# A change to a kernel

A Trainium2 kernel in raw Bass. Each change is traced through the code before it is run; then its result is given, and at the end why.

## The inputs

From the reference program:

~~~python
kernel_name = 'mk_vit_tower_postln_d1_tok_img768_r4_0e045a'
~~~

The reference program's inputs, by name, type and shape:

~~~text
x: float32 [64, 3, 224, 224]
L0_tok_W: float32 [192, 768]
L0_attn_log_slope: float32 [12]
L0_attn_Wq: float32 [192, 192]
L0_attn_Wk: float32 [192, 192]
L0_attn_Wv: float32 [192, 192]
L0_attn_Wo: float32 [192, 192]
L0_attn_Wg1: float32 [192, 16]
L0_attn_Wg2: float32 [16, 192]
L0_attn_ln_w: float32 [192]
L0_attn_ln_b: float32 [192]
L0_ffn_slots: float32 [64, 192]
L0_ffn_scale: float32 [64]
L0_ffn_fc1_weight: float32 [64, 192, 768]
L0_ffn_fc1_bias: float32 [64, 768]
L0_ffn_fc2_weight: float32 [64, 768, 192]
L0_ffn_fc2_bias: float32 [64, 192]
L0_ffn_norm_weight: float32 [192]
~~~

## The kernel

This version passes the check below. Parts that the changes do not touch are left out, as marked.

~~~python
from contextlib import ExitStack
import concourse.bass as bass
from concourse import mybir
F32 = mybir.dt.float32
F32R = mybir.dt.float32r
ALU = mybir.AluOpType
ACT = mybir.ActivationFunctionType
AX = mybir.AxisListType.X
NB, C_IN, IMG, PATCH = 64, 3, 224, 16
GRID = IMG // PATCH
TOK = GRID * GRID
T = TOK // 2
PT = 2 * TOK
NP = NB // 2
D = 192
KP = PATCH * PATCH * C_IN // 128
G = D // 2
H = 12
HD = D // H
HA = 8
HB = H - HA
DA, DB = HA * HD, HB * HD
# ... lines 23 to 28 left out
S = 64
# ... lines 30 to 50 left out
LG_AT = 2 * D
def vit_tower(nc, xT, W, Wq, Wk, Wv, Wo, Wg1, Wg2, log_slope, row_slope, ln_w, ln_b, slots, scale, fc1, fc1b, fc2, fc2b,
# ... lines 53 to 58 left out
    with ExitStack() as ctx:
        def sb(name, shape):
            return ctx.enter_context(nc.sbuf_tensor(name, shape, F32))
        def sb_r(name, shape):
            return ctx.enter_context(nc.sbuf_tensor(name, shape, F32R))
        def sem(name):
            return ctx.enter_context(nc.semaphore(name))
        ps = ctx.enter_context(nc.psum_tensor("ps", [128, 8, BANK], F32))
# ... lines 67 to 69 left out
        ident = sb("ident", [128, 128])
# ... lines 71 to 74 left out
        def placer(at):
            at = [at]
            def place(name, shape, dtype=F32):
                size = 4
# ... lines 79 to 93 left out
        kA, kB = place("kA", [128, PT]), place("kB", [128, TOK])
# ... lines 95 to 131 left out
        hb = sb("hb", [T, 4, D])
        t2 = sb("t2", [T, 4, D])
        gn = sb("gn", [T, 4, D])
        h2 = sb("h2", [T, 4, D])
        xn = sb("xn", [T, 4, D])
        tokT = sb("tokT", [G, 2, PT])
        slT = sb("slT", [G, 2, S])
# ... lines 139 to 143 left out
        lnw, lnb, nw = sb("lnw", [T, D]), sb("lnb", [T, D]), sb("nw", [T, D])
        slst = sb("slst", [S, 4])
        st1, mv1 = sb("st1", [T, 4, 6]), sb("mv1", [T, 4, 2])
        st2, mv2 = sb("st2", [T, 4, 6]), sb("mv2", [T, 4, 2])
# ... lines 148 to 159 stand in the diff
        cst = sb("cst", [128, TOK])
        st3, mv3 = sb("st3", [T, DEEP, 4, 6]), sb("mv3", [T, DEEP, 4, 2])
        rstd3, nb3 = sb("rstd3", [T, DEEP, 4]), sb("nb3", [T, DEEP, 4])
# ... lines 163 to 175 left out
        kt_mm, kts_rdy, s_mm, s_sb = sem("kt_mm"), sem("kts_rdy"), sem("s_mm"), sem("s_sb")
        w_split, tables = sem("w_split"), sem("tables")
        zh_rdy, zl_rdy = sem("zh_rdy"), sem("zl_rdy")
        g_mm, g_sb = sem("g_mm"), sem("g_sb")
        q_mm, q_sb = sem("q_mm"), sem("q_sb")
# ... lines 181 to 183 left out
        val_mm, pv_mm, og_sb = sem("val_mm"), sem("pv_mm"), sem("og_sb")
# ... lines 185 to 187 left out
        t1_rdy, t2_rdy = sem("t1_rdy"), sem("t2_rdy")
        mv2_rdy, ra_rdy = sem("mv2_rdy"), sem("ra_rdy")
        ve1_rdy, ve2_rdy, ve4_rdy, nrb_rdy = sem("ve1_rdy"), sem("ve2_rdy"), sem("ve4_rdy"), sem("nrb_rdy")
# ... lines 191 to 199 stand in the diff
        dt_mm, DT_sb = sem("dt_mm"), sem("DT_sb")
        y_mm, y_sb, yT_mm, yT_sb = sem("y_mm"), sem("y_sb"), sem("yT_mm"), sem("yT_sb")
        cb_mm, cb_sb, comb_stored = sem("cb_mm"), sem("cb_sb"), sem("comb_stored")
# ... lines 203 to 229 left out
        def phase3(eng, step):
            for n in range(DEEP):
                step(n, n, 0)
# ... lines 233 to 238 stand in the diff
        @block.sync
        def _(sp):
# ... lines 241 to 253 left out
            for at in (D, D + ZL):
                sp.dma_start(wqst[:, :, at:at + RANK], Wg1).then_inc(qk_loaded, 16)
# ... lines 256 to 264 left out
            def store_comb(j):
                sp.wait_ge(cb_sb, j + 1)
                sp.dma_start(comb_dram[j], cst[:, :]).then_inc(comb_stored, 16)
# ... lines 268 to 323 left out
            def load_y2(u0, u1, p0, p1, there):
                for a in range(2):
                    rows = slice(64 * a + 2 * u0, 64 * a + 2 * u1)
# ... lines 327 to 346 left out
        def _(pool):
# ... lines 348 to 359 left out
            pool.affine_select(out=mask[:, :], in_=mask[:, :], compare_op=ALU.is_ge, fill=0.0, base=0,
                               pattern=[[-HD, HA]], channel_multiplier=1).then_inc(mask_st, 1)
            pool.wait_ge(mask_st, 2)
            pool.affine_select(out=mask[:, :], in_=mask[:, :], compare_op=ALU.is_ge, fill=0.0, base=HD - 1,
                               pattern=[[HD, HA]], channel_multiplier=-1).then_inc(mask_st, 1)
# ... lines 365 to 380 left out
            def slot_norms():
                pool.wait_ge(sl_st, 1)
                pool.tensor_tensor(slst[:, 1:2], slst[:, 0:1], expo[0:S, 1, 0:1], ALU.pow).then_inc(sl_st, 1)
                pool.wait_ge(sl_st, 2)
                pool.tensor_scalar(slst[:, 1:2], slst[:, 1:2], EPS, None, ALU.max).then_inc(sl_st, 1)
            def step(i, c, d, e, f, more):
                low_h(i, 0)
                if at_start(i):
                    causal_decays()
# ... lines 390 to 401 stand in the diff
                qa = qA[:, :, :].rearrange("p b (a c m) -> p b a c m", a=2, c=2)[:, :, :, 1]
                pool.tensor_tensor(qd[:, 0:2], qa[:, 0], qa[:, 1], ALU.add).then_inc(qs_rdy, 1)
                pool.wait_ge(q_sb, 2 * i + 2)
                pool.tensor_tensor(qd[:, 2], qB[:, 0, T:TOK], qB[:, 1, T:TOK], ALU.add).then_inc(qs_rdy, 1)
                pool.wait_ge(qs_rdy, 2 * i + 1)
                pool.tensor_tensor(qd[:, 0:2], qd[:, 0:2], qdec[:, 0].unsqueeze(1).to_broadcast([128, 2, T]),
                                   ALU.mult).then_inc(qd_rdy, 1)
                pool.wait_ge(qs_rdy, 2 * i + 2)
                pool.tensor_tensor(qd[:, 2], qd[:, 2], qdec[:, 1], ALU.mult).then_inc(qd_rdy, 1)
# ... lines 411 to 421 left out
            def inverse_norms(j):
                pool.wait_ge(nrm_rdy, j + 1)
                pool.tensor_tensor(invn[:, :], nrm[:, :], expo[0:T, 0], ALU.pow).then_inc(invn_rdy, 1)
# ... lines 425 to 430 left out
            def token_scales(j):
                pool.wait_ge(mv2_rdy, 4 * j + 4)
                pool.tensor_tensor(ve2[:, 0], mv2[:, :, 1], expo[0:T, 3], ALU.add).then_inc(ve2_rdy, 1)
                pool.tensor_scalar(ve2[:, 1], mv2[:, :, 1], 1.0 + EPS, EPS * EPS, ALU.mult, ALU.add)\
                    .then_inc(ve2_rdy, 1)
                pool.wait_ge(ve2_rdy, 2 * j + 2)
                if not (isinstance(j, int) and j == 0):
# ... lines 438 to 450 stand in the diff
                if not (isinstance(j, int) and j == 0):
                    pool.wait_ge(cb_mm, j)
                pool.tensor_tensor(Cn[:, :, :], Ec[:, :, :], crec[:, :].unsqueeze(2).to_broadcast([T, 4, S]),
                                   ALU.mult).then_inc(Cn_rdy, 1)
            phase1(pool, step)
            one, last = NP - 2, NP - 1
# ... lines 457 to 467 stand in the diff
            def slot_step(u, n, v):
                if not (isinstance(u, int) and u < 2):
# ... lines 470 to 481 left out
            def bias(p, n):
# ... lines 483 to 498 left out
        def _(act):
            act.wait_ge(slopes_loaded, 32)
            act.wait_ge(dist_st, 4)
            def decays(heads):
                for h in heads:
                    c = h if h < HA else HA + h
                    act.activation(dec[:, h, :], dist[:, :], ACT.Exp, scale=slope[:, c:c + 1]).then_inc(dec_exp, 1)
            def round_x(i, k):
                act.wait_ge(x_loaded, 16 * i + 16)
                c = slice(k * KP // 2, (k + 1) * KP // 2)
                act.activation(xh[:, c], x_sb[:, c], ACT.Copy).then_inc(xh_rdy, 1)
# ... lines 510 to 513 left out
            act.activation(kdec[:, :], slope[:, :], ACT.Exp, scale=left[:, 0:1]).then_inc(tables, 1)
            for g in range(2):
                act.activation(qdec[:, g], steps[:, :], ACT.Exp, scale=rslope[:, g:g + 1]).then_inc(tables, 1)
            act.wait_ge(parity_rdy, 2)
            act.wait_ge(zeroed, 2)
            def use_table(func):
                act.activation(warm[:, 1:2], warm[:, 0:1], func)
            def step(i, c, d, e, f, more):
                if c:
                    for g, n in enumerate((slice(0, PT), slice(PT, COLS))):
                        act.wait_ge(og_sb, 2 * i - 1 + g)
                        act.activation(ogh[:, n], og[:, n], ACT.Copy).then_inc(ogh_rdy, 1)
                if d:
                    second_norm(i - 2)
# ... lines 528 to 541 stand in the diff
                act.activation(kA[:, :], ps[:, K_AT[0], 0:PT], ACT.Silu).then_inc(k_sb, 1)
                act.wait_ge(q_mm, 2 * i + 1)
                act.activation(qA[:, 0], ps[:, Q_AT[0], 0:PT], ACT.Silu, scale=parity[:, 0:1])
                act.activation(qA[:, 1], ps[:, Q_AT[0], 0:PT], ACT.Silu, scale=parity[:, 1:2]).then_inc(q_sb, 1)
                turned_v(i, 0)
                act.wait_ge(q_mm, 2 * i + 2)
                act.activation(zs[0:GZ, :], ps[DB:DB + GZ, Q_AT[1], 0:PT], ACT.Copy).then_inc(zh_rdy, 1)
# ... lines 549 to 554 left out
                for a in range(2):
                    for b in range(2):
                        last = act.activation(qB[DB * a:DB * a + DB, b],
# ... lines 558 to 567 stand in the diff
                act.activation(gt[:, 0:PT], ps[:, 0, 0:PT], ACT.Tanh, scale=0.5).then_inc(g_sb, 1)
                act.wait_ge(g_mm, 2 * i + 2)
                for a in range(2):
# ... lines 571 to 583 stand in the diff
                src = ps[0:T, V_AT[a], 0:2 * D].rearrange("p (j q d) -> p j q d", q=2, d=HD)
                act.activation(dst[:, :, 0:4:3, :], src, ACT.Silu).then_inc(v_sb, 1)
            def squares(j):
                for t in range(4):
                    act.wait_ge(gn_rdy, 4 * j + t + 1)
                    act.activation(ysq[:, t], gn[0:T, t], ACT.Square, accum_out=ss[:, t:t + 1]).then_inc(ss_rdy, 1)
            def second_norm(j):
# ... lines 591 to 593 left out
                for t in range(4):
                    act.activation(h2[0:T, t], t2[0:T, t], ACT.Identity, scale=ra[:, 0, t:t + 1],
                                   bias=mur[:, t:t + 1]).then_inc(h2_rdy, 1)
            def turned_h(i):
                act.wait_ge(hT_mm, 2 * i + 1)
                act.activation(hT[:, 0], ps[:, 0, 0:PT], ACT.Copy).then_inc(hT_sb, 1)
                act.wait_ge(hT_sb, i + 1)
# ... lines 601 to 655 stand in the diff
                    .then_inc(gelu_rdy, 1)
                if not (isinstance(u, int) and u == 0):
# ... lines 658 to 663 left out
            def out_step(p, n, w):
# ... lines 665 to 668 left out
                for t in range(4):
                    act.activation(o_sb[:, n, t], res[:, n, t], ACT.Identity,
                                   bias=nb3[:, n, t:t + 1], scale=rstd3[:, n, t:t + 1]).then_inc(o_rdy, 1)
# ... lines 672 to 675 left out
        def _(dve):
            dve.memset(ident[:, :], 0.0).then_inc(ident_st, 1)
# ... lines 678 to 685 left out
            dve.tensor_copy(zs[:, :].rearrange("p (a n) -> p a n", a=2), vpad[0:ZK, 0:2, 0:TOK]).then_inc(zeroed, 1)
            dve.wait_ge(mask_st, 3)
            for b in range(2):
                dve.reduce_sum(parity[:, b:b + 1], mask[:, b:HA:2], AX).then_inc(parity_rdy, 1)
            dve.wait_ge(ident_st, 2)
            dve.tensor_tensor(pick[:, :], ident[:, 0:S], ident[:, S:128], ALU.add).then_inc(pick_sum, 1)
# ... lines 692 to 746 left out
            def first_norm(j, x):
# ... lines 748 to 754 left out
                for t in tiles(x):
                    dve.scalar_tensor_tensor(t2[0:T, t], product_of(t), mv1[:, t, 0:1], lnw[:, :],
                                             ALU.subtract, ALU.mult).then_inc(t1_rdy, 1)
            def residual(j, x):
                dve.wait_ge(rstd1_rdy, 2 * j + x + 1)
                for a, t in enumerate(tiles(x)):
                    dve.wait_ge(t1_rdy, 4 * j + 2 * x + a + 1)
                    dve.scalar_tensor_tensor(t2[0:T, t], t2[0:T, t], rstd1[:, t:t + 1], hb[0:T, t],
                                             ALU.mult, ALU.add).then_inc(t2_rdy, 1)
# ... lines 764 to 770 left out
            def tokens(j):
# ... lines 772 to 778 stand in the diff
                                             ALU.subtract, ALU.mult).then_inc(gn_rdy, 1)
            def token_norms(j):
                dve.wait_ge(ss_rdy, 4 * j + 4)
                dve.wait_ge(ra_rdy, j + 1)
                dve.tensor_tensor(nra[:, :], ss[:, :], amp, ALU.mult).then_inc(nra_rdy, 1)
                dve.wait_ge(nra_rdy, j + 1)
                dve.tensor_tensor(nrb[:, :], nra[:, :], amp, ALU.mult).then_inc(nrb_rdy, 1)
                dve.wait_ge(nrb_rdy, j + 1)
                dve.tensor_scalar(nrm[:, :], nrb[:, :], EPS * EPS, None, ALU.max).then_inc(nrm_rdy, 1)
# ... lines 788 to 796 stand in the diff
                    dve.tensor_tensor(hT[64 * x:64 * x + 64, 1], ps[0:64, 1, 0:PT], kA[0:64, :],
# ... lines 798 to 808 left out
            def gated(i, g):
                c = slice(0, PT) if g == 0 else slice(PT, COLS)
                dve.wait_ge(pv_mm, 2 * i + g + 1)
# ... lines 812 to 833 stand in the diff
            def token_sums(j):
                dve.wait_ge(Ec_rdy, j + 1)
                dve.reduce_sum(csum[:, :], Ec[:, :, :], AX).then_inc(csum_rdy, 1)
                dve.wait_ge(csum_rdy, j + 1)
                dve.reciprocal(crec[:, :], csum[:, :]).then_inc(crec_rdy, 1)
            def step(i, c, d, e, f, more):
# ... lines 840 to 846 left out
                if isinstance(i, int) and i == 1:
                    slots_kept()
                if d:
# ... lines 850 to 870 stand in the diff
                if c:
# ... lines 872 to 881 left out
                    dve.wait_ge(tables, 3)
# ... lines 883 to 913 stand in the diff
            mean_shifts(one)
# ... lines 915 to 942 stand in the diff
                dve.wait_ge(tr_mm, u + 1)
                dve.tensor_copy(hgT[:, :, :].rearrange("p (x j) b -> p x (j b)", x=2), ps[:, 2:4, 0:FH])\
                    .then_inc(hgT_rdy, 1)
                if not (isinstance(u, int) and u < Y2):
# ... lines 947 to 967 left out
            def shift(p, n):
                dve.wait_ge(rstd3_rdy, p + 1)
                dve.scalar_tensor_tensor(nb3[:, n], mv3[:, n, :, 0], -1.0, rstd3[:, n],
                                         ALU.mult, ALU.mult).then_inc(nb3_rdy, 1)
# ... lines 972 to 974 left out
        def _(pe):
            pe.wait_ge(ident_st, 2)
            def idle_products(bank, count):
                for _ in range(count):
                    pe.matmul(ps[:, bank, 0:128], ident[:, :], ident[:, :], start=True, stop=True)
            def product(out, hi, lo, x_hi, x_lo, start, stop):
                pe.matmul(out, hi, x_lo, start=start, stop=False)
                pe.matmul(out, lo, x_hi, start=False, stop=False)
# ... lines 983 to 989 stand in the diff
                        if bank == Q_AT[1]:
# ... lines 991 to 996 stand in the diff
                    for w, h in ((hi, hTl), (lo, hTh), (hi, hTh)):
                        for g, (bank, m) in enumerate(zip(banks, groups)):
                            rows = slice(64 * g, 64 * g + 64)
                            last = w is hi and h is hTh
                            mm = pe.matmul(ps[0:m.stop - m.start, bank, 0:PT], w[rows, 1, m], h[rows, 1],
                                           start=False, stop=last)
                            if last:
                                mm.then_inc(done, 1)
# ... lines 1005 to 1011 left out
            def gate(i):
                pe.wait_ge(q_sb, 2 * i + 2)
                pe.wait_ge(zl_rdy, i + 1)
                pe.matmul(ps[:, 0, 0:PT], gw[:, 0:DA], zs[:, :], start=True, stop=True).then_inc(g_mm, 1)
                pe.matmul(ps[0:DB, 1, 0:PT], gw[:, DA:D], zs[:, :], start=True, stop=True).then_inc(g_mm, 1)
# ... lines 1017 to 1022 left out
            def project_out(j, x):
# ... lines 1024 to 1030 left out
                for o, w in ((ogh, wol), (ogl, woh), (ogh, woh)):
                    for a in range(2):
                        rows = slice(DB * a, DB * a + DB)
                        mm = pe.matmul(ps[0:T, SC_AT + 2 * x + a, 0:D], o[rows, n], w[rows, 1],
                                       start=False, stop=(o is ogh and w is woh))
                mm.then_inc(wo_mm, 1)
# ... lines 1037 to 1044 stand in the diff
                            pe.wait_ge(xl0_rdy, k - KP // 2 + 1)
                        else:
                            pe.wait_ge(xl_rdy, KP * i + k + 1)
                        mm = product(ps[:, 0, 0:PT], wh[:, k], wl[:, k], xh[:, k], xl[:, k], k == 0, k == KP - 1)
# ... lines 1049 to 1052 left out
            def scores(i, k, c):
                if k == 0:
                    pe.wait_ge(k_sb, 2 * i + 1)
                    pe.wait_ge(q_sb, 2 * i + 1)
# ... lines 1057 to 1059 left out
                for mt in range(2):
                    n = slice(k * TOK + mt * T, k * TOK + mt * T + T) if k < 2 else slice(mt * T, mt * T + T)
                    for r in range(4):
                        rows = slice(32 * r, 32 * r + 32)
                        keys, queries = (kA, qA) if k < 2 else (kB, qB)
                        mm = pe.matmul(ps[0:T, SC_AT + r, mt * TOK:(mt + 1) * TOK].rearrange("p (b n) -> p b n", b=2),
                                       keys[rows, n], queries[rows, :, n], start=True, stop=True)
                mm.then_inc(sc_mm, 1)
# ... lines 1068 to 1075 stand in the diff
                    for r in range(4):
                        a, pair = (x, r) if x < 2 else (r // 2, HA // 2 + r % 2)
                        v = vpad[:, 2 * a].rearrange("p (j q d) -> p j q d", q=4, d=HD)
                        mm = pe.matmul(ps[32 * r:32 * r + 32, 7, 2 * HD * x:2 * HD * x + 2 * HD]
# ... lines 1080 to 1083 left out
            def values(i, k):
                if k == 0:
                    pe.wait_ge(kts_rdy, i + 1)
# ... lines 1087 to 1089 left out
                for mt in range(2):
                    for odd in range(2):
                        for r in range(4):
                            a, h = (k, 2 * r + odd) if k < 2 else (r // 2, HA + 2 * (r % 2) + odd)
                            at = (a * TOK if k < 2 else 0) + mt * T
# ... lines 1095 to 1102 left out
            def carried(i, g):
                for x in ((0, 1), (2,))[g]:
                    for r in range(4):
                        rows, at = slice(32 * r, 32 * r + 32), (x * TOK if x < 2 else 0) + T
                        mm = pe.matmul(ps[rows, 6 + g, at:at + T], state[rows, x], qd[rows, x],
                                       start=False, stop=(x > 0))
                mm.then_inc(pv_mm, 1)
            def slot_inputs_turned(j, bank, at):
                pe.wait_ge(y_sb, j + 1)
                pe.transpose(ps[:, bank, at:at + 2 * S], ysb[:, 0:128], ident[:, :])
                for odd in range(2):
                    mm = pe.matmul(ps[64 * odd:64 * odd + 64, bank, at + 2 * S:at + 3 * S], ysb[:, 128:D],
                                   ident[:, odd:128:2], start=True, stop=True)
                mm.then_inc(yT_mm, 1)
# ... lines 1117 to 1156 stand in the diff
                    pe.wait_ge(hT_sb, i + 1)
                    for t in range(4):
                        at = (t % 2) * D
                        mm = pe.transpose(ps[0:T, 6 + t // 2, at:at + 128], hT[:, 0, t * T:(t + 1) * T], ident[:, :])
                    mm.then_inc(ht_mm, 1)
                else:
                    pe.wait_ge(hx_rdy, 2 * i + 2)
                    for mt in range(2):
                        for a in range(2):
                            rows, at, n = slice(64 * a, 64 * a + 64), mt * D + 128, (2 * a + mt) * T
                            mm = pe.matmul(ps[0:T, 6 + a, at:at + 64], hT[rows, 1, n:n + T],
                                           ident[rows, rows], start=True, stop=True)
            def step(i, c, d, e, f, more):
                embed(i, 0, c, e)
                if isinstance(i, int) and i == 1:
# ... lines 1172 to 1189 stand in the diff
                    pe.wait_ge(w_split, 12)
                rows_of_v(i, 0)
                rows_of_v(i, 1)
                h_turned(i, 0)
# ... lines 1194 to 1269 stand in the diff
            def fc2_pair(u, n):
                pe.wait_ge(hgT_rdy, u + 1)
                if not (isinstance(u, int) and u < 2):
                    pe.wait_ge(y2st_rdy, u - 1)
                for k in range(FJ):
                    for s in range(2):
                        at = 64 * half_of(s, k // 3)
# ... lines 1277 to 1279 left out
            def slot_step(u, n, v):
# ... lines 1281 to 1290 left out
                for x in range(2):
                    f = slice(x * FH, (x + 1) * FH)
# ... lines 1293 to 1298 stand in the diff
                        at, half = 64 * half_of(s, x), slice(64 * s, 64 * s + 64)
                        mm = pe.matmul(ps[at:at + 64, x, 0:FH], yT1[half, u], w1v[n][half, 2, f],
# ... lines 1301 to 1328 left out
def kernel(**inputs):
# ... lines 1330 to 1334 left out
    def rows(w):
# ... lines 1336 to 1370 left out
~~~

## The check

Each version is built for the chip and then run in the instruction-level simulator with its race detector on. The run must end, and the outputs must be finite and agree with the reference within bounds. A version can fail by a data race, a semaphore race, a deadlock, NaN or inf, wrong values, a read of memory that it has not written, or a refusal by the build. The simulator fills memory that was never written with NaN and refuses most reads of bytes that still belong to an earlier tile.

## Change 1, to the kernel above

~~~diff
--- before.py
+++ after.py
@@ -148,12 +148,13 @@
         rstd1, ve1, ve2, ra = sb("rstd1", [T, 4]), sb("ve1", [T, 4]), sb("ve2", [T, 2, 4]), sb("ra", [T, 2, 4])
         rstd2, amp, mur = ra[:, 0], ra[:, 1], sb("mur", [T, 4])
         ss, nra, nrb, nrm, invn, cosc = (sb(n, [T, 4]) for n in ("ss", "nra", "nrb", "nrm", "invn", "cosc"))
+        size, size_last = sb("size", [T, 4]), sb("size_last", [T, 4])
         expo = sb("expo", [128, 4, 4])
         ve = sb("ve", [128, DEEP, 4])
         Es = sb("Es", [128, TOK])
         lneg, lsum, lrec = (sb(n, [128, 1]) for n in ("lneg", "lsum", "lrec"))
         DT = sb("DT", [T, 2, 128])
-        Lt, Lc, Ec, Cn = (sb(n, [T, 4, S]) for n in ("Lt", "Lc", "Ec", "Cn"))
+        Lc, Ec, Cn = (sb(n, [T, 4, S]) for n in ("Lc", "Ec", "Cn"))
         cmx, csum, crec = (sb(n, [T, 4]) for n in ("cmx", "csum", "crec"))
         ysb, ysq = sb("ysb", [128, D]), sb("ysq", [T, 4, D])
         warm = sb("warm", [1, 2])
@@ -191,9 +192,10 @@
         mur_rdy = sem("mur_rdy")
         h2_rdy, gn_rdy, xn_rdy, ss_rdy = sem("h2_rdy"), sem("gn_rdy"), sem("xn_rdy"), sem("ss_rdy")
         nra_rdy, nrm_rdy, invn_rdy, cosc_rdy = (sem(n) for n in ("nra_rdy", "nrm_rdy", "invn_rdy", "cosc_rdy"))
+        size_rdy = sem("size_rdy")
         h2_stored = sem("h2_stored")
         tokT_mm, tokT_sb = sem("tokT_mm"), sem("tokT_sb")
-        lg_mm, Lt_rdy, lneg_rdy = sem("lg_mm"), sem("Lt_rdy"), sem("lneg_rdy")
+        lg_mm, lg_sb, lneg_rdy = sem("lg_mm"), sem("lg_sb"), sem("lneg_rdy")
         Es_rdy, lrec_rdy = sem("Es_rdy"), sem("lrec_rdy")
         lt_mm, cmx_rdy, Lc_rdy, Ec_rdy = (sem(n) for n in ("lt_mm", "cmx_rdy", "Lc_rdy", "Ec_rdy"))
         csum_rdy, crec_rdy, Cn_rdy = sem("csum_rdy"), sem("crec_rdy"), sem("Cn_rdy")
@@ -233,6 +235,7 @@
             with eng.Fori(1, NP // DEEP) as w:
                 for n in range(DEEP):
                     step(DEEP * w + n, n, w)
+        CB_AT = 3 * S
         def at_start(w):
             return isinstance(w, int) and w == 0
         block = ctx.enter_context(nc.Block())
@@ -390,12 +393,12 @@
                 if c:
                     first_norm(i - 1, 0)
                 if d:
-                    scaled_tokens(i - 2)
+                    inverse_norms(i - 2)
                 low_h(i, 1)
                 if c:
                     first_norm(i - 1, 1)
                 if d:
-                    inverse_norms(i - 2)
+                    unit_tokens(i - 2)
                 if more:
                     split_x(i + 1, range(KP // 2))
                 pool.wait_ge(q_sb, 2 * i + 1)
@@ -438,13 +441,12 @@
                     pool.wait_ge(cosc_rdy, j)
                 pool.tensor_tensor(ra[:, :, :], ve2[:, :, :], expo[0:T, 0].unsqueeze(1).to_broadcast([T, 2, 4]),
                                    ALU.pow).then_inc(ra_rdy, 1)
-            def scaled_tokens(j):
-                pool.wait_ge(ra_rdy, j + 1)
-                pool.wait_ge(gn_rdy, 4 * j + 4)
+            def unit_tokens(j):
+                pool.wait_ge(cosc_rdy, j + 1)
                 if not (isinstance(j, int) and j == 0):
                     pool.wait_ge(y_mm, j)
                 for t in range(4):
-                    pool.tensor_tensor(xn[0:T, t], gn[0:T, t], amp[:, t:t + 1].to_broadcast([T, D]), ALU.mult)\
+                    pool.tensor_tensor(xn[0:T, t], gn[0:T, t], cosc[:, t:t + 1].to_broadcast([T, D]), ALU.mult)\
                         .then_inc(xn_rdy, 1)
             def combine_weights(j):
                 pool.wait_ge(crec_rdy, j + 1)
@@ -457,11 +459,10 @@
             first_norm(last, 0)
             inverse_norms(one)
             first_norm(last, 1)
-            scaled_tokens(one)
+            unit_tokens(one)
             token_scales(last)
+            inverse_norms(last)
             combine_weights(one)
-            inverse_norms(last)
-            scaled_tokens(last)
             combine_weights(last)
             pool.wait_ge(bias1_rdy, 2)
             pool.wait_ge(pick_sum, 1)
@@ -528,14 +529,13 @@
                 turned_h(i)
                 if d:
                     squares(i - 2)
-                if d:
-                    act.wait_ge(tokT_mm, i - 1)
-                    act.activation(tokT[:, :, :], ps[0:G, 6:8, 0:PT], ACT.Copy).then_inc(tokT_sb, 1)
                 act.wait_ge(hT_mm, 2 * i + 2)
                 act.activation(kA[0:64, :], ps[64:128, 1, 0:PT], ACT.Copy).then_inc(hlo_sb, 1)
                 use_table(ACT.Silu)
                 act.wait_ge(hx_rdy, 2 * i + 2)
                 act.activation(hTh[:, 1], hT[:, 1], ACT.Copy).then_inc(hTh_rdy, 1)
+                if e:
+                    slot_inputs_scaled(i - 3)
                 if more:
                     round_x(i + 1, 0)
                 act.wait_ge(k_mm, 2 * i + 1)
@@ -558,10 +558,11 @@
                                               ps[0:DB, Q_AT[1], a * TOK:(a + 1) * TOK],
                                               ACT.Silu, scale=parity[0:DB, b:b + 1])
                 last.then_inc(q_sb, 1)
+                if d:
+                    token_rows(i - 2)
                 if e:
-                    combine_kept(i - 3, 0, f)
-                if more:
-                    round_x(i + 1, 1)
+                    slot_inputs_kept(i - 3, 1, 0)
+                    combine_kept(i - 3, 1, f)
                 if c:
                     act.wait_ge(og_sb, 2 * i)
                 act.wait_ge(g_mm, 2 * i + 1)
@@ -571,13 +572,21 @@
                     last = act.activation(gt[DB * a:DB * a + DB, PT:COLS], ps[0:DB, 1, a * TOK:(a + 1) * TOK],
                                           ACT.Tanh, scale=0.5)
                 last.then_inc(g_sb, 1)
+                if more:
+                    round_x(i + 1, 1)
                 if d:
                     use_table(ACT.Exp)
+                    logits_kept(i - 2)
                     slot_exponentials(i - 2)
-                    if e:
-                        slot_inputs_kept(i - 3, 1, 0)
-                    dispatch(i - 2)
                     token_exponentials(i - 2)
+            def token_rows(j):
+                act.wait_ge(tokT_mm, j + 1)
+                act.activation(tokT[:, :, :], ps[0:G, 6:8, 0:PT], ACT.Copy).then_inc(tokT_sb, 1)
+            def logits_kept(j):
+                act.wait_ge(lg_mm, j + 1)
+                if not (isinstance(j, int) and j == 0):
+                    act.wait_ge(dt_mm, j)
+                act.activation(Es[:, :], ps[:, 0, 0:TOK], ACT.Copy).then_inc(lg_sb, 1)
             def turned_v(i, a):
                 act.wait_ge(v_mm, 2 * i + a + 1)
                 dst = vpad[:, 2 * a:2 * a + 2].rearrange("p t (j q d) -> p (t j) q d", q=4, d=HD)
@@ -601,55 +610,52 @@
                 act.activation(hTh[:, 0], hT[:, 0], ACT.Copy).then_inc(hTh_rdy, 1)
             def slot_exponentials(j):
                 act.wait_ge(lneg_rdy, j + 1)
-                act.activation(Es[:, :], ps[:, 0, 0:TOK], ACT.Exp, bias=lneg[:, 0:1],
+                act.wait_ge(lt_mm, j + 1)
+                act.activation(Es[:, :], Es[:, :], ACT.Exp, bias=lneg[:, 0:1],
                                accum_out=lsum[:, 0:1]).then_inc(Es_rdy, 1)
             def token_exponentials(j):
                 act.wait_ge(Lc_rdy, j + 1)
                 act.activation(Ec[:, :, :], Lc[:, :, :], ACT.Exp).then_inc(Ec_rdy, 1)
-            def dispatch(j):
-                act.wait_ge(dt_mm, j + 1)
-                act.activation(DT[:, :, :], ps[0:T, 0, 0:256].rearrange("p (c s) -> p c s", c=2),
-                               ACT.Copy).then_inc(DT_sb, 1)
+            def slot_inputs_scaled(j):
                 act.wait_ge(lrec_rdy, j + 1)
                 act.wait_ge(y_mm, j + 1)
-                act.activation(ysb[:, :], ps[:, 1, 0:D], ACT.Identity, scale=lrec[:, 0:1]).then_inc(y_sb, 1)
+                act.activation(ysb[:, :], ps[:, 7, 0:D], ACT.Identity, scale=lrec[:, 0:1]).then_inc(y_sb, 1)
             def combine_kept(j, bank, again):
                 if again:
                     act.wait_ge(comb_stored, 16 * j)
                 act.wait_ge(cb_mm, j + 1)
-                act.activation(cst[:, :], ps[:, bank, 0:TOK], ACT.Copy).then_inc(cb_sb, 1)
+                act.activation(cst[:, :], ps[:, bank, CB_AT:CB_AT + TOK], ACT.Copy).then_inc(cb_sb, 1)
             def slot_inputs_kept(j, bank, at):
                 act.wait_ge(yT_mm, j + 1)
                 for dst, c in ((yT0, slice(at, at + 2 * S)), (yT1, slice(at + 2 * S, at + 3 * S))):
                     act.activation(dst[:, :, :].rearrange("x s (a p) -> x a s p", a=2)[:, :, :, j],
                                    ps[:, bank, c].rearrange("x (a s) -> x a s", a=2), ACT.Copy).then_inc(yT_sb, 1)
             phase1(act, step)
-            def token_rows(j):
-                act.wait_ge(tokT_mm, j + 1)
-                act.activation(tokT[:, :, :], ps[0:G, 6:8, 0:PT], ACT.Copy).then_inc(tokT_sb, 1)
             one, last = NP - 2, NP - 1
             for g, n in enumerate((slice(0, PT), slice(PT, COLS))):
                 act.wait_ge(og_sb, 2 * last + 1 + g)
                 act.activation(ogh[:, n], og[:, n], ACT.Copy).then_inc(ogh_rdy, 1)
             second_norm(one)
             squares(one)
+            slot_inputs_scaled(one - 1)
+            slot_inputs_kept(one - 1, 1, 0)
+            combine_kept(one - 1, 1, True)
             token_rows(one)
-            slot_inputs_kept(one - 1, 0, TOK)
-            combine_kept(one - 1, 0, True)
-            use_table(ACT.Exp)
+            logits_kept(one)
             slot_exponentials(one)
-            dispatch(one)
-            slot_inputs_kept(one, 5, 0)
             token_exponentials(one)
             squares(last)
+            slot_inputs_scaled(one)
+            slot_inputs_kept(one, 5, 0)
             token_rows(last)
+            combine_kept(one, 4, True)
+            logits_kept(last)
+            slot_exponentials(last)
+            token_exponentials(last)
+            slot_inputs_scaled(last)
+            slot_inputs_kept(last, 5, 0)
             second_norm(last)
-            combine_kept(one, 4, True)
-            slot_exponentials(last)
-            dispatch(last)
-            token_exponentials(last)
-            slot_inputs_kept(last, 5, 0)
-            combine_kept(last, 4, True)
+            combine_kept(last, 6, True)
             def slot_step(u, n, v):
                 act.wait_ge(fc1_mm, u + 1)
                 act.activation(hg[:, :].rearrange("p (x f) -> p x f", x=2), ps[:, 0:2, 0:FH], ACT.Gelu)\
@@ -772,7 +778,6 @@
                 dve.wait_ge(mv2_rdy, 4 * j + 4)
                 if not (isinstance(j, int) and j == 0):
                     dve.wait_ge(xn_rdy, 4 * j)
-                    dve.wait_ge(tokT_mm, j)
                     dve.wait_ge(ss_rdy, 4 * j)
                 for t in range(4):
                     dve.scalar_tensor_tensor(gn[0:T, t], t2[0:T, t], mv2[:, t, 0:1], nw[:, :],
@@ -788,9 +793,21 @@
             def mean_shifts(j):
                 dve.wait_ge(ra_rdy, j + 1)
                 dve.scalar_tensor_tensor(mur[:, :], mv2[:, :, 0], -1.0, rstd2, ALU.mult, ALU.mult).then_inc(mur_rdy, 1)
-            def cosine_scales(j):
+            def cosine_scales(j, norms):
                 dve.wait_ge(invn_rdy, j + 1)
+                if not (isinstance(j, int) and j == 0):
+                    dve.wait_ge(xn_rdy, 4 * j)
                 dve.tensor_tensor(cosc[:, :], amp, invn[:, :], ALU.mult).then_inc(cosc_rdy, 1)
+                dve.tensor_tensor(norms[:, :], nrm[:, :], invn[:, :], ALU.mult).then_inc(size_rdy, 1)
+            def dispatch_scaled(j, norms):
+                dve.wait_ge(dt_mm, j + 1)
+                dve.wait_ge(size_rdy, j + 1)
+                if not (isinstance(j, int) and j == 0):
+                    dve.wait_ge(y_mm, j)
+                dve.tensor_tensor(DT[:, :, :].rearrange("p k (a s) -> p k a s", a=2),
+                                  ps[0:T, 6, 0:256].rearrange("p (k a s) -> p k a s", k=2, a=2),
+                                  norms[:, :].rearrange("p (a k) -> p k a", a=2).unsqueeze(3)
+                                  .to_broadcast([T, 2, 2, S]), ALU.mult).then_inc(DT_sb, 1)
             def summed_h(i):
                 dve.wait_ge(hlo_sb, i + 1)
                 for x in range(2):
@@ -812,22 +829,16 @@
                 dve.wait_ge(g_sb, 2 * i + g + 1)
                 dve.scalar_tensor_tensor(og[:, c], gt[:, c], 1.0, ps[:, 6 + g, 0:(PT, TOK)[g]],
                                          ALU.add, ALU.mult).then_inc(og_sb, 1)
-            def cosines(j):
-                dve.wait_ge(lg_mm, j + 1)
-                dve.wait_ge(cosc_rdy, j + 1)
-                lg = ps[0:T, 6:8, LG_AT:LG_AT + 2 * S].rearrange("p x (t s) -> p x t s", s=S)
-                dve.tensor_tensor(Lt[:, :, :].rearrange("p (t x) s -> p x t s", x=2), lg,
-                                  cosc[:, :].rearrange("p (x t) -> p x t", x=2).unsqueeze(3)
-                                  .to_broadcast([T, 2, 2, S]), ALU.mult).then_inc(Lt_rdy, 1)
             def shifted_logits(j):
-                dve.wait_ge(Lt_rdy, j + 1)
-                dve.reduce_max(cmx[:, :], Lt[:, :, :], AX).then_inc(cmx_rdy, 1)
+                dve.wait_ge(lt_mm, j + 1)
+                lt = ps[0:T, 1, 0:4 * S].rearrange("p (t s) -> p t s", s=S)
+                dve.reduce_max(cmx[:, :], lt, AX).then_inc(cmx_rdy, 1)
                 dve.wait_ge(cmx_rdy, j + 1)
-                dve.tensor_tensor(Lc[:, :, :], Lt[:, :, :], cmx[:, :].unsqueeze(2).to_broadcast([T, 4, S]),
+                dve.tensor_tensor(Lc[:, :, :], lt, cmx[:, :].unsqueeze(2).to_broadcast([T, 4, S]),
                                   ALU.subtract).then_inc(Lc_rdy, 1)
             def slot_maxima(j):
-                dve.wait_ge(lt_mm, j + 1)
-                dve.reduce_max(lneg[:, :], ps[:, 0, 0:TOK], AX, negate=True).then_inc(lneg_rdy, 1)
+                dve.wait_ge(lg_sb, j + 1)
+                dve.reduce_max(lneg[:, :], Es[:, :], AX, negate=True).then_inc(lneg_rdy, 1)
             def slot_sums(j):
                 dve.wait_ge(Es_rdy, j + 1)
                 dve.reciprocal(lrec[:, :], lsum[:, :]).then_inc(lrec_rdy, 1)
@@ -850,21 +861,23 @@
                     tokens(i - 2)
                 if c:
                     first_norm(i - 1, 0)
+                if e:
+                    dispatch_scaled(i - 3, size)
+                if d:
+                    token_norms(i - 2)
+                if c:
                     residual(i - 1, 0)
                 summed_h(i)
                 if at_start(i):
                     value_weights()
                 if c:
                     residual_statistics(i - 1, 0)
+                if d:
+                    cosine_scales(i - 2, size)
                 if c:
                     first_norm(i - 1, 1)
-                if d:
-                    token_norms(i - 2)
-                if c:
                     residual(i - 1, 1)
                     residual_statistics(i - 1, 1)
-                if d:
-                    cosine_scales(i - 2)
                 dve.wait_ge(zh_rdy, i + 1)
                 dve.tensor_tensor(zs[ZT:ZK, :], ps[DB:DB + RANK, Q_AT[1], 0:PT], zs[0:RANK, :].bitcast(F32),
                                   ALU.subtract).then_inc(zl_rdy, 1)
@@ -883,31 +896,27 @@
                 decay(i, 0)
                 dve.wait_ge(kt_mm, i + 1)
                 dve.tensor_tensor(kts[:, :].rearrange("p (h d) -> p h d", d=HD),
-                                  ps[0:T, 6, 0:2 * D].rearrange("p (h d) -> p h d", d=HD),
+                                  ps[0:T, 0, 0:2 * D].rearrange("p (h d) -> p h d", d=HD),
                                   kdec[:, :].unsqueeze(2).to_broadcast([T, 2 * H, HD]),
                                   ALU.mult).then_inc(kts_rdy, 1)
-                if d:
-                    cosines(i - 2)
                 decay(i, 1)
-                if d:
-                    slot_maxima(i - 2)
                 dve.wait_ge(s_mm, i + 1)
                 dve.tensor_tensor(state[:, :, :].rearrange("p x (q d) -> p x q d", d=HD),
                                   ps[:, 7, 0:6 * HD].rearrange("p (x q d) -> p x q d", q=2, d=HD),
                                   parity[:, :].unsqueeze(1).unsqueeze(3).to_broadcast([128, 3, 2, HD]),
                                   ALU.mult).then_inc(s_sb, 1)
                 decay(i, 2)
-                if d:
-                    slot_sums(i - 2)
                 if at_start(i):
                     output_weights()
                 gated(i, 0)
                 if d:
+                    slot_maxima(i - 2)
                     shifted_logits(i - 2)
                 gated(i, 1)
                 if at_start(i):
                     slot_rows()
                 if d:
+                    slot_sums(i - 2)
                     token_sums(i - 2)
             phase1(dve, step)
             one, last = NP - 2, NP - 1
@@ -915,28 +924,32 @@
             for g, n in enumerate((slice(0, PT), slice(PT, COLS))):
                 dve.wait_ge(ogh_rdy, 2 * last + 1 + g)
                 dve.tensor_tensor(ogl[:, n], og[:, n], ogh[:, n].bitcast(F32), ALU.subtract).then_inc(ogl_rdy, 1)
+            dispatch_scaled(one - 1, size)
             tokens(one)
             first_norm(last, 0)
             token_norms(one)
             first_norm(last, 1)
             residual(last, 0)
-            cosine_scales(one)
-            cosines(one)
+            cosine_scales(one, size)
             residual(last, 1)
             residual_statistics(last, 0)
             residual_statistics(last, 1)
+            tokens(last)
             slot_maxima(one)
-            tokens(last)
+            shifted_logits(one)
             slot_sums(one)
-            shifted_logits(one)
             token_norms(last)
+            dispatch_scaled(one, size)
             mean_shifts(last)
             token_sums(one)
-            cosine_scales(last)
-            cosines(last)
+            cosine_scales(last, size_last)
+            dve.wait_ge(cosc_rdy, NP)
+            for t in range(4):
+                dve.tensor_scalar(hb[0:T, t], gn[0:T, t], cosc[:, t:t + 1], None, ALU.mult).then_inc(xn_rdy, 1)
             slot_maxima(last)
             shifted_logits(last)
             slot_sums(last)
+            dispatch_scaled(last, size_last)
             token_sums(last)
             def slot_step(u, n, v):
                 m = n % Y2
@@ -983,7 +996,7 @@
                 return pe.matmul(out, hi, x_hi, start=False, stop=stop)
             KEYS = (K_AT, wkh, wkl, (slice(0, DA), slice(DA, D)), k_mm)
             QUERIES = (Q_AT, wqh, wql, (slice(0, DA), slice(DA, D + GZ)), q_mm)
-            def projected(i):
+            def projected(i, e):
                 pe.wait_ge(hTl_rdy[0], i + 1)
                 for banks, hi, lo, groups, done in (KEYS, QUERIES):
                     for bank, m in zip(banks, groups):
@@ -991,6 +1004,8 @@
                             pe.wait_ge(hx_rdy, 2 * i + 2)
                         product(ps[0:m.stop - m.start, bank, 0:PT], hi[:, 0, m], lo[:, 0, m], hTh[:, 0], hTl[:, 0],
                                 True, False)
+                if e:
+                    pe.wait_ge(y_sb, i - 2)
                 h_turned(i, 1)
                 pe.wait_ge(hTl_rdy[1], i + 1)
                 for banks, hi, lo, groups, done in (KEYS, QUERIES):
@@ -1037,8 +1052,8 @@
             def embed(i, g, c, e):
                 if c:
                     pe.wait_ge(g_sb, 2 * i - 1 + g)
-                if e and g == 1:
-                    pe.wait_ge(y_sb, i - 2)
+                if e:
+                    pe.wait_ge((lg_sb, Lc_rdy)[g], i - 2)
                 for k in range(KP):
                     if g == 0:
                         if at_start(i) and k >= KP // 2:
@@ -1068,8 +1083,8 @@
             def keys_turned(i):
                 pe.wait_ge(k_sb, 2 * i + 2)
                 for a in range(2):
-                    pe.transpose(ps[0:T, 6, a * DA:(a + 1) * DA], kA[:, a * TOK:a * TOK + T], ident[:, :])
-                pe.transpose(ps[0:T, 6, 2 * DA:2 * D], kB[:, 0:T], ident[:, :]).then_inc(kt_mm, 1)
+                    pe.transpose(ps[0:T, 0, a * DA:(a + 1) * DA], kA[:, a * TOK:a * TOK + T], ident[:, :])
+                pe.transpose(ps[0:T, 0, 2 * DA:2 * D], kB[:, 0:T], ident[:, :]).then_inc(kt_mm, 1)
             def states(i):
                 pe.wait_ge(kts_rdy, i + 1)
                 for x in range(3):
@@ -1117,40 +1132,38 @@
             def combine_turned(j, bank):
                 pe.wait_ge(Cn_rdy, j + 1)
                 for k in range(2):
-                    mm = pe.transpose(ps[:, bank, k * T:(k + 1) * T], Cn[:, 2 * k:2 * k + 2, :], ident[0:T, 0:T])
+                    mm = pe.transpose(ps[:, bank, CB_AT + k * T:CB_AT + (k + 1) * T], Cn[:, 2 * k:2 * k + 2, :], ident[0:T, 0:T])
                 mm.then_inc(cb_mm, 1)
-            def token_features(j):
-                pe.wait_ge(gn_rdy, 4 * j + 4)
+            def token_features(j, rows):
+                pe.wait_ge(xn_rdy, 4 * j + 4)
                 for t in range(4):
                     for k in range(2):
-                        mm = pe.transpose(ps[0:G, 6 + k, t * T:(t + 1) * T], gn[0:T, t, k * G:(k + 1) * G],
+                        mm = pe.transpose(ps[0:G, 6 + k, t * T:(t + 1) * T], rows[0:T, t, k * G:(k + 1) * G],
                                           ident[0:T, 0:T])
                 mm.then_inc(tokT_mm, 1)
-            def logits(j):
+            def logits(j, a):
                 pe.wait_ge(tokT_sb, j + 1)
-                for t in range(4):
-                    at = LG_AT + S * (t % 2)
-                    for k in range(2):
-                        mm = pe.matmul(ps[0:T, 6 + t // 2, at:at + S], tokT[0:G, k, t * T:(t + 1) * T], slT[:, k, :],
-                                       start=(k == 0), stop=(k == 1))
-                mm.then_inc(lg_mm, 1)
+                for k in range(2):
+                    mm = pe.matmul(ps[64 * a:64 * a + 64, 0, 0:TOK], slT[:, k, :], tokT[0:G, k, a * TOK:(a + 1) * TOK],
+                                   start=(k == 0), stop=(k == 1))
+                if a:
+                    mm.then_inc(lg_mm, 1)
             def logits_turned(j):
-                pe.wait_ge(Lt_rdy, j + 1)
+                pe.wait_ge(lg_sb, j + 1)
                 for k in range(2):
-                    mm = pe.transpose(ps[:, 0, k * T:(k + 1) * T], Lt[0:T, 2 * k:2 * k + 2, :], ident[0:T, 0:T])
+                    mm = pe.transpose(ps[0:T, 1, 128 * k:128 * k + 128], Es[:, k * T:(k + 1) * T], ident[:, :])
                 mm.then_inc(lt_mm, 1)
             def dispatch_turned(j):
                 pe.wait_ge(Es_rdy, j + 1)
                 for k in range(2):
-                    mm = pe.transpose(ps[0:T, 0, 128 * k:128 * k + 128], Es[:, k * T:(k + 1) * T], ident[:, :])
+                    mm = pe.transpose(ps[0:T, 6, 128 * k:128 * k + 128], Es[:, k * T:(k + 1) * T], ident[:, :])
                 mm.then_inc(dt_mm, 1)
-            def slot_inputs(j):
-                pe.wait_ge(xn_rdy, 4 * j + 4)
+            def slot_inputs(j, rows):
                 pe.wait_ge(DT_sb, j + 1)
                 for k in range(2):
                     for a in range(2):
-                        mm = pe.matmul(ps[64 * a:64 * a + 64, 1, 0:D], DT[:, k, 64 * a:64 * a + 64],
-                                       xn[0:T, 2 * a + k], start=(k == 0), stop=(k == 1))
+                        mm = pe.matmul(ps[64 * a:64 * a + 64, 7, 0:D], DT[:, k, 64 * a:64 * a + 64],
+                                       rows[0:T, 2 * a + k], start=(k == 0), stop=(k == 1))
                 mm.then_inc(y_mm, 1)
             def h_turned(i, k):
                 if k == 0:
@@ -1172,18 +1185,18 @@
                     slots_turned()
                 if c:
                     project_out(i - 1, 0)
-                if d:
-                    token_features(i - 2)
+                if e:
+                    dispatch_turned(i - 3)
                 embed(i, 1, c, e)
                 if c:
                     project_out(i - 1, 1)
+                if e:
+                    slot_inputs(i - 3, xn)
                 if at_start(i):
                     pe.wait_ge(w_split, 8)
                 if c:
                     pe.wait_ge(t1_rdy, 4 * i - 2)
-                if d:
-                    pe.wait_ge(tokT_sb, i - 1)
-                projected(i)
+                projected(i, e)
                 if c:
                     pe.wait_ge(t1_rdy, 4 * i)
                 if at_start(i):
@@ -1194,76 +1207,85 @@
                 scores(i, 0, c)
                 pe.wait_ge(hb_sb, i + 1)
                 if d:
-                    logits(i - 2)
+                    token_features(i - 2, xn)
                 keys_turned(i)
                 if e:
-                    combine_turned(i - 3, 0)
+                    pe.wait_ge(zl_rdy, i + 1)
+                    pe.wait_ge(q_sb, 2 * i + 2)
+                    combine_turned(i - 3, 1)
+                    slot_inputs_turned(i - 3, 1, 0)
                 scores(i, 1, c)
+                pe.wait_ge(kts_rdy, i + 1)
                 if e:
+                    pe.wait_ge(yT_sb, 2 * i - 4)
                     pe.wait_ge(cb_sb, i - 2)
                 gate(i)
                 if d:
-                    pe.wait_ge(Lt_rdy, i - 1)
+                    pe.wait_ge(tokT_sb, i - 1)
                 values(i, 0)
                 states(i)
                 if d:
                     pe.wait_ge(g_sb, 2 * i + 1)
-                    logits_turned(i - 2)
+                    logits(i - 2, 0)
                 scores(i, 2, c)
+                if d:
+                    logits(i - 2, 1)
                 carried_ready(i)
                 values(i, 1)
-                if e:
+                carried(i, 0)
+                if d:
                     pe.wait_ge(g_sb, 2 * i + 2)
-                    slot_inputs_turned(i - 3, 1, 0)
-                carried(i, 0)
-                if d:
-                    dispatch_turned(i - 2)
+                    logits_turned(i - 2)
                 values(i, 2)
-                if d:
-                    pe.wait_ge(g_sb, 2 * i + 2)
-                    if e:
-                        pe.wait_ge(yT_sb, 2 * i - 4)
-                    slot_inputs(i - 2)
                 carried(i, 1)
             def drain():
                 one, last = NP - 2, NP - 1
-                idle_products(0, 8)
+                pe.wait_ge(og_sb, 2 * NP)
+                dispatch_turned(one - 1)
+                idle_products(0, 7)
                 project_out(last, 0)
-                token_features(one)
+                slot_inputs(one - 1, xn)
                 project_out(last, 1)
-                combine_turned(one - 1, 0)
-                slot_inputs_turned(one - 1, 0, TOK)
-                logits(one)
-                idle_products(1, 6)
+                pe.wait_ge(Lc_rdy, one)
+                combine_turned(one - 1, 1)
+                slot_inputs_turned(one - 1, 1, 0)
+                idle_products(0, 6)
+                token_features(one, xn)
+                idle_products(0, 4)
+                logits(one, 0)
+                logits(one, 1)
+                pe.wait_ge(t1_rdy, 4 * NP)
+                idle_products(2, 2)
+                pe.wait_ge(yT_sb, 2 * one)
                 pe.wait_ge(cb_sb, one)
-                pe.wait_ge(yT_sb, 2 * one)
                 logits_turned(one)
-                idle_products(1, 8)
+                idle_products(2, 5)
                 dispatch_turned(one)
-                idle_products(1, 2)
-                slot_inputs(one)
-                pe.wait_ge(t1_rdy, 4 * NP)
+                idle_products(2, 2)
+                slot_inputs(one, xn)
+                idle_products(2, 2)
                 slot_inputs_turned(one, 5, 0)
-                idle_products(2, 8)
-                token_features(last)
+                idle_products(2, 3)
+                token_features(last, hb)
                 idle_products(2, 4)
-                logits(last)
+                logits(last, 0)
+                logits(last, 1)
                 combine_turned(one, 4)
-                idle_products(2, 2)
+                pe.wait_ge(Lc_rdy, one + 1)
                 logits_turned(last)
                 idle_products(2, 6)
                 dispatch_turned(last)
                 idle_products(2, 2)
-                slot_inputs(last)
+                slot_inputs(last, hb)
+                idle_products(2, 4)
                 pe.wait_ge(yT_sb, 2 * last)
                 slot_inputs_turned(last, 5, 0)
-                pe.wait_ge(cb_sb, last)
-                combine_turned(last, 4)
+                idle_products(2, 6)
             idle_products(7, 18)
             pe.wait_ge(w_split, 4)
             phase1(pe, step)
             drain()
-            pe.wait_ge(cb_sb, NP)
+            pe.wait_ge(cb_sb, NP - 1)
             pe.wait_ge(yT_sb, 2 * NP)
             def half_of(s, x):
                 return s if x == 0 else 1 - s
@@ -1293,6 +1315,8 @@
                     for s in range(2):
                         at = 64 * half_of(s, x)
                         pe.matmul(ps[at:at + 64, x, 0:FH], y_u[:, u, s], w1v[n][:, s, f], start=False, stop=False)
+                if start:
+                    combine_turned(NP - 1, 6)
                 for x in range(2):
                     f = slice(x * FH, (x + 1) * FH)
                     for s in range(2):
~~~

### Trace

1. Hunks in order.
- Buffers: adds `size`, `size_last` [T,4]; drops `Lt` [T,4,64].
- Semaphores: adds `size_rdy`; `lg_sb` takes the place of `Lt_rdy`.
- `CB_AT = 192` shifts the combine columns to 192:388.
- Pool: `inverse_norms` moves ahead of `low_h(i, 1)`. `unit_tokens` (xn = gn·cosc) replaces `scaled_tokens`.
- ACT: `slot_inputs_scaled` reads bank 7, `token_rows` comes later, `logits_kept` copies bank 0 to `Es`, the exponential runs in place, and the drain is reordered.
- DVE: `dispatch_scaled` reads bank 6, `shifted_logits` reads bank 1, `slot_maxima` reads `Es`, kts reads bank 0, and the last tokens go to `hb`.
- PE: logits are produced transposed in bank 0, their turn is in bank 1, DT is in bank 6, y is in bank 7, kt is in bank 0; `combine_turned(NP - 1, 6)` moves into the fc1 step.

2. Algebra. `nrm` is ss·amp² with a floor and `invn` is its power, taken as −1/2 (the `expo` fill is left out). So `size` = nrm·invn is the norm, and size·cosc = nrm·invn·amp·invn = amp. DT·size times gn·cosc is therefore the old product. The logits carry cosc through xn.

3. Index order. Tile t of `tokT` sits at t·98. `logits(j, a)` takes columns a·196 onward, so Es[64a+s, 98k+p] is tile 2a+k. The turn puts it at bank 1 column 128k+64a+s, so Lc slot 2k+a is tile 2a+k. The old `"p (t x) s"` gave the same order. `norms "p (a k) -> p k a"` matches DT's (k, a, s). The values agree.

4. Does bank 0 have live readers when `keys_turned` writes it? The `hx_rdy` wait for `Q_AT[1]` suggests that this bank is 1; the constants are left out. `keys_turned` waits `k_sb` 2i+2, and `scores(i,0)` waited `q_sb` 2i+1. The old `combine_turned(i-3, 0)` wrote bank 0 right after the same waits. Before `gate` overwrites kt there is the new `pe.wait_ge(kts_rdy, i + 1)`. `logits(i-2,0)` follows `g_sb` 2i+1, and the next `embed` waits `lg_sb` i−2, which is the count after j=i−3. The bank is guarded.

5. Bank 1. `combine_turned` and `slot_inputs_turned` follow `zl_rdy` i+1 and `q_sb` 2i+2, the pair that `gate` uses. Columns 0:192 and 192:388 are disjoint. `gate` waits `yT_sb` 2i−4 = 2(i−2) and `cb_sb` i−2. `logits_turned` waits `g_sb` 2i+2. `embed(i+1,1)` waits `Lc_rdy` i−1, set once DVE has read lt.

6. Banks 6 and 7. `dispatch_turned(i-3)` comes after `project_out(i-1, 0)`, which contracts both head groups and so should need both gated halves; its waits are left out. Its DT is read before `DT_sb`, which `slot_inputs` waits for. y in bank 7 is protected from `h_turned(i,1)` by `y_sb` i−2. `token_features` follows `hb_sb` i+1, and `values`/`states` follow `tokT_sb` i−1.

7. Could the step deadlock? Take i=3. DVE: tokens(1), first_norm(2,0), dispatch_scaled(0), token_norms(1), residual(2,0), summed_h(3), cosine_scales(1).
- `dt_mm` 1 comes from PE before `embed(3,1)`.
- `ss_rdy` 8 comes from ACT after `turned_h(3)`, which needs only `embed(3,0)`.
- Pool `inverse_norms(1)` needs only token_norms, and `low_h(3,1)` then needs summed_h.
- `unit_tokens(1)` waits `cosc_rdy` 2 and `y_mm` 1, and `slot_inputs(0)` precedes `projected(3)`.
- `token_features(1)` waits `xn_rdy` 8, which pool's four increments give.

No cycle appears.

8. Late part of the step. DVE `slot_maxima` follows gated(i,0), which needs `carried(i,0)`. PE reaches `logits_turned` after that, needing only ACT's `g_sb` 2i+2 and `lg_sb`. ACT's `logits_kept` needs `lg_mm`, issued after `scores(i,2)`, which rests on earlier decays. `gated(i,1)` after `shifted_logits` blocks nothing on that chain. `round_x(i+1,1)` is now after the tanh; where its half is split is left out, though the waiting `embed` belongs to the next trip.

9. Overwrites across trips. `Es`: `logits_kept` waits `dt_mm` j, and the in-place exponential waits `lt_mm` and `lneg_rdy`. `DT`: `y_mm` j. `cosc`: `xn_rdy` 4j. `xn`: `y_mm` j, and `token_features(j-1)` precedes that on PE. `lrec`: slot_sums(i−2) waits for an exponential issued behind `slot_inputs_scaled(i-3)`, where the ScalarE queue is FIFO. `ysb`: `slot_inputs_kept` waited `yT_mm`. `tokT`: `lg_mm` was waited for. `Ec`: `combine_kept` waited `cb_mm` first. `size` is read and rewritten on DVE, a write after a read, and between the two DVE waits in `token_norms` for `nra_rdy`, which a later DVE instruction than the read raises.

10. Removed wait: `tokens` no longer has `tokT_mm`. Its purpose was PE reading `gn`; PE now reads `xn`. The remaining readers of `gn` are covered by `xn_rdy` 4j and `ss_rdy` 4j.

11. Drain, one=30, last=31. PE waits `og_sb` 64, then dispatch_turned(29). The idle products into bank 0 come after `Es_rdy` 30, hence after `logits_kept(29)`. `Lc_rdy` 30 guards bank 1. `token_features(30)` comes after `y_sb` 30, waited for in slot_inputs_turned. `yT_sb` 60 and `cb_sb` 30 precede logits_turned(30). Banks 2, 4 and 5 come after `t1_rdy` 128.

ACT and DVE: squares(31) follows token_exponentials(30), which needs shifted_logits(30), placed before token_norms(31). Pool inverse_norms(31) precedes combine_weights(30), whose `cb_mm` 30 is already met. dispatch_scaled(30) needs `dt_mm` 31, and no wait loops back.

12. Is `xn_rdy` raced by two engines? DVE's four increments follow its own wait on `xn_rdy` 124, so pool's are all in; PE's wait for 128 needs all of them. `hb` was last read by residual(31), whose statistics feed tokens(31) through `mv2_rdy`. The reads of `gn` follow `ss_rdy` 128. `cosc_rdy` NP covers the scalar operand. `size_last` keeps dispatch(31) apart from `size`.

13. Tail. PE now waits `cb_sb` 31 and `yT_sb` 64. Fc1 overwrites bank 1, where DVE read lt(31). ACT issues slot_inputs_kept(31) after token_exponentials(31), which waited `Lc_rdy` 32, so `yT_sb` 64 covers it. Bank 6 for the combine has DT read before `DT_sb` 32. fc2 into that bank would need a gelu that ACT issues after `combine_kept(last, 6)`.

Does the move deadlock? ACT waits `cb_mm` 32 before the first gelu, and PE issues it inside fc1, before `fc1_mm`. The definition of `start` and the place of the sync engine's wait on `cb_sb` 32 relative to the fc1 weight loads are left out.

14. Operands. `dispatch_scaled` has one PSUM input and writes SBUF. Logit matmuls write 64 partitions at 0 or 64, and 196 columns fit a bank. Their accumulation groups lie in different quadrants, and the Trainium skill's PSUM page treats such groups as independent. The tensors' own bytes per partition shrink by 992.

15. Weighing. No fault follows from the printed lines. The riskiest new access is fc1 and the combine turn reusing banks 1 and 6 at the tail, closed by `pe.wait_ge(yT_sb, 2 * NP)` and `dve.wait_ge(dt_mm, j + 1)` with `DT_sb`. The remaining doubt is a hang through the unseen `start` or the sync order. The forecast is a pass.

Verdict before the run: it passes the check (chance of passing: 80 in 100).

### Result

The version passed the check. It also gave the right result on a Trainium2 chip.

## Why change 1 passed

A near version failed with a data race:

~~~text
PsumBankConflict: PSUM bank conflict (core 0): Activation READ(ps) and the earlier PE WRITE(ps) both use PSUM bank 1, partitions 0-31, and nothing orders them: the earlier instruction is PE instruction #783 and engine Activation is only synchronized with PE instructions through #781.
Prior Instruction I-3634 :  PE Matmult out=[dt.float32@ps_set+802:[[4096, 128], [1, 98]]] in=[dt.float32@ident_set:[[128, 98], [1, 98]], dt.float32@Cn_set+128:[[256, 98], [1, 128]]] start_tensor_calc=True stop_tensor_calc=True is_transpose=True tile_size=(128, 128) tile_position=(0, 0)  update:S[cb_mm]++1
[cut]
~~~

From that version to this one:

~~~diff
--- before.py
+++ after.py
@@ -1213,6 +1213,6 @@
                     pe.wait_ge(zl_rdy, i + 1)
                     pe.wait_ge(q_sb, 2 * i + 2)
+                    combine_turned(i - 3, 1)
                     slot_inputs_turned(i - 3, 1, 0)
-                    combine_turned(i - 3, 1)
                 scores(i, 1, c)
                 pe.wait_ge(kts_rdy, i + 1)
~~~

The tightest place is bank 1 in a step with `e`. PE turns two results into it. ScalarE drains them with `slot_inputs_kept(i - 3, 1, 0)`, which waits only `yT_mm`, then `combine_kept(i - 3, 1, f)`, which waits `cb_mm`. PE issues `combine_turned(i - 3, 1)` before `slot_inputs_turned(i - 3, 1, 0)`. The `yT_mm` increment sits on the last product, and the TensorE page says matmuls complete in program order. So that one wait also covers both combine transposes. `gate` then waits `yT_sb` and `cb_sb` before it overwrites the bank.

The near version swapped the two calls. After `yT_mm` ScalarE could read columns 0:192 while the combine transposes were still writing. The message fits: Activation is synchronized through PE #781, while the conflicting write #783 increments `cb_mm`. Its offset 802 is 512 + 290, and 290 = `CB_AT` 192 + 98, the k=1 transpose in bank 1. That #781 is the `yT_mm` product and the read is in `slot_inputs_kept` is likely; the message names neither.

Deciding rule, from the message and the PSUM page: two engines conflict by bank and quadrant, so disjoint columns do not help. The page reports the collision on silicon; the near version on a chip is not run.

The trace in hindsight. The forecast was right, but the deciding place was not closed. Step 5 came nearest: "Columns 0:192 and 192:388 are disjoint" is true, yet says nothing about ScalarE reading one range while PE writes the other in the same bank. The call order and the `yT_mm` wait were never compared. Step 15 put the main risk at the tail instead.

One index slips in step 4: after `logits(i-2,0)` the next `embed` is that of trip i+1, which waits `lg_sb` i−1, the count after j=i−2; the conclusion stands. Recounted: 802 lies in the second combine transpose; 1024 − 32 = 992 bytes of tensor data; `xn_rdy` 124 = 4·31.

Steps 2, 4, 6, 8 and 13 rested partly on left-out lines: the `expo` fill, the bank constants, `project_out`'s waits, the place of the x split, and `start` with the sync order. The pass settles the hang feared in step 13 for the combine turn inside fc1.

To carry over. When two PE results share a PSUM bank and quadrant, PE writes the second without waiting for the first to be drained, and another engine drains them under separate semaphores, check that the first drain's wait covers PE's last write of the two. Compare PE's issue order with the reader's wait order, since disjoint columns are no protection.
